# A change to a kernel

A Trainium2 kernel in raw Bass. Each change is traced through the code before it is run; then its result is given, and at the end why.

## The inputs

The reference program's inputs, by name, type and shape:

~~~text
x: float32 [16, 256, 256]
ctx_1024: float32 [16, 256, 256]
L0_attn_in_proj_w: float32 [256, 544]
L0_attn_conv_w: float32 [4, 1, 544]
L0_attn_conv_b: float32 [544]
L0_attn_theta: float32 [1, 1, 32, 8, 4]
L0_attn_decay_slopes: float32 [28]
L0_attn_anchor_slopes: float32 [4]
L0_attn_score_scale: float32 [32]
L0_attn_deriv_logits: float32 [3]
L0_attn_norm_scale: float32 [64]
L0_attn_W_re: float32 [32, 8]
L0_attn_W_im: float32 [32, 8]
L0_attn_out_proj_w: float32 [256, 256]
L0_xattn_Wq: float32 [256, 256]
L0_xattn_bq: float32 [256]
L0_xattn_Wk: float32 [256, 256]
L0_xattn_bk: float32 [256]
L0_xattn_Wv: float32 [256, 256]
L0_xattn_bv: float32 [256]
L0_xattn_Wo: float32 [256, 256]
L0_xattn_bo: float32 [256]
L0_ffn_W_Q: float32 [256, 256]
L0_ffn_W_K: float32 [256, 256]
L0_ffn_W_O: float32 [256, 256]
L0_ffn_W_inv: float32 [256, 256]
L0_ffn_V_fwd: float32 [8, 256, 64]
L0_ffn_W_fwd: float32 [8, 256, 64]
L0_ffn_U_fwd: float32 [8, 256, 64]
L0_ffn_b_fwd: float32 [8, 256]
L0_ffn_V_inv: float32 [8, 256, 64]
L0_ffn_W_inv_exp: float32 [8, 256, 64]
L0_ffn_U_inv: float32 [8, 256, 64]
L0_ffn_b_inv: float32 [8, 256]
L0_ffn_router_w1: float32 [256, 256]
L0_ffn_router_b1: float32 [256]
L0_ffn_router_w2: float32 [8, 256]
L0_ffn_router_b2: float32 [8]
L0_ffn_alpha_bi: float32 []
L0_ffn_expert_bias: float32 [8]
~~~

## The kernel

This version passes the check below. Parts that the changes do not touch are left out, as marked.

~~~python
import concourse.bass as bass
from concourse import mybir
from contextlib import ExitStack
import math
import numpy as np
F32 = mybir.dt.float32
F32R = mybir.dt.float32r
BF16 = mybir.dt.bfloat16
I32 = mybir.dt.int32
ALU = mybir.AluOpType
ACT = mybir.ActivationFunctionType
AX = mybir.AxisListType
P = 128
B, L, D = 16, 256, 256
AT_CORR, AT_TOPK, AT_WEIGHTS, AT_APPLY, AT_BACK = 2, 3, 5, 5, 7
SEQ = 2
T = SEQ * L
NCHUNK = B // SEQ
NQ = T // P
DT = D // P
# ... lines 21 to 25 left out
KEXP, R = 8, 64
NJ = 2 * KEXP * R // P
# ... lines 28 to 31 left out
WIDTHS = dict(ident=P, heads=2 * HEADS, headm=8, pos=L, rn=2, m0=2, sign=2, alpha=1, own=1, scores=6, slope=1, deriv=8,
              taps=NZ * TAPS, conv_b=NZ, theta=2 * M, y=2 * M * HD, scale=2 * M)
COLUMN = {}
C_END = 0
for _name, _width in WIDTHS.items():
# ... lines 37 to 56 stand in the diff
    return [(kind, n) for n in over for kind in kinds.split()]
LAYER_NORM = each("res", range(2)) + each("stats aggr", range(NQ))
NORM = each("norm", range(NQ))
Z_ORDER = [0, 1, 2, 3]
PE_A = Steps("pe_a", ["zs"] + each("z", Z_ORDER) + each("pe", range(2))
             + each("y", range(M)) + ["S"] + each("fe out", range(2)))
VEC_A = Steps("vec_a", [("tap", j, t) for j in Z_ORDER for t in (2, 1, 0)] + [("stap", t) for t in (2, 1, 0)]
              + ["clip", "expo", "plow", "den", "guard", "w", "wd", "flow"]
              + each("p2 g gf y", range(2)) + each("frac mom scan", range(UNITS))
              + [] + LAYER_NORM)
ACT_A = Steps("act_a", each("silu p1", range(2)) + ["zs", "exp", "phigh", "e", "ln", "f", "fhigh"]
              + each("z", Z_ORDER) + each("turns abs cos sin sq", range(UNITS)) + NORM)
POOL_A = Steps("pool_a", each("rstd", range(4)))
SPEC = ["qa", "qb", "ka", "kb", "va", "vb"]
PE_B = Steps("pe_b", each("xf cf out", range(2)) + ["ot"] + SPEC + ["corr", "wt", "wf"])
ACT_B = Steps("act_b", each("xf cf", range(2)) + ["ot"] + SPEC + ["exp", "wt"] + NORM)
# ... lines 73 to 79 stand in the diff
POOL_C = Steps("pool_c", each("rstd", range(8)))
VEC_C = Steps("vec_c", ["cum", "max", "sub", "sum", "inv", "weight", "hi", "r1", "mid", "r2", "lo"]
              + each("cw prod", range(NJ)) + LAYER_NORM)
BANK_A = {("zs",): 2, ("z", 0): 1, ("out", 0): 0, ("out", 1): 0, ("z", 1): 0, ("pe", 0): 2, ("pe", 1): 2,
          ("z", 2): 1, ("z", 3): 0, ("Y", 0): 2, ("Y", 1): 0, ("S",): 1, ("fe", 0): 1, ("fe", 1): 1}
H = P // 2
def halves(h):
    return [(0, 0), (1, 3)] if h == 0 else [(0, 1), (1, 2)]
BANK_B = {("cf", 0): 3, ("cf", 1): 4, ("xf", 0): 3, ("xf", 1): 4, ("qa",): 3, ("qb",): 4, ("ka",): 3,
          ("kb",): 4, ("va",): 3, ("vb",): 4, ("corr",): 3, ("wt",): 4, ("wf",): 3, ("ot", 0): 4,
# ... lines 90 to 92 left out
for _j in range(NJ):
# ... lines 94 to 96 left out
for _j in range(1, NJ, 2):
# ... lines 98 to 103 left out
def before(banks, i, group):
    order = list(banks)
    mine = [g for g in order if banks[g] == banks[group]]
# ... lines 107 to 110 left out
def bank_z(i, j):
    return 4 + j if is_first(i) and j >= 2 else BANK_A[("z", j)]
def staged(step):
    def run(i, *which):
        if i is not None:
            step(i, *which)
    return run
def is_first(i):
    return isinstance(i, int) and i == 0
def decoder_kernel(nc, x, ctx_in, out_proj, wq, bq, wk, bk, wv, bv, wo, bo, f_q, f_k, f_ot, f_invt, v_fwd,
                   w_fwd, u_fwd, v_inv, w_inv, u_inv, r_w1t, r_b1, r_b2, alpha, ebias,
                   consts, r_w2t, b_both, in_proj, x_t, dft, idft, expand, select, out):
    ctx = ExitStack()
    with ctx:
        def sb(name, shape, dt=F32):
            return ctx.enter_context(nc.sbuf_tensor(name, shape, dt))
        def sem(name):
            return ctx.enter_context(nc.semaphore(name))
        ctx.enter_context(nc.allow_non_contiguous_dma("small weights, once"))
        cst = sb("cst", [P, C_END])
        def column(name):
            return cst[:, COLUMN[name]]
        ident = column("ident")
        hsel = column("heads").rearrange("p (h k) -> p h k", h=2)
# ... lines 135 to 140 left out
        dl = column("deriv")
# ... lines 142 to 151 left out
        wopj = sb("wopj", [P, DT, D])
# ... lines 153 to 157 left out
        wqs, wks, wvs, wos = (sb(n, [P, DT, D]) for n in ("wqs", "wks", "wvs", "wos"))
        bsel = sb("bsel", [P, 2, P], BF16)
        brow = sb("brow", [P, 3, D], BF16)
        fdft = sb("fdft", [P, 2, L])
        fidft = sb("fidft", [P, 2, L])
        mv = sb("mv", [P, DT, 2, KEXP * R])
        mw = sb("mw", [P, DT, 2, KEXP * R])
        mr = sb("mr", [P, DT, 2, D])
        up = sb("up", [P, NJ, D])
        bp = sb("bp", [P, D])
        bp3 = sb("bp3", [P, PARTS, D], BF16)
        identb = sb("identb", [P, P], BF16)
        w2t = sb("w2t", [P, DT, 32])
        fold2 = sb("fold2", [P, H])
        negi = sb("negi", [SEQ * XH, SEQ * XH])
        rb1 = sb("rb1", [P, DT])
        rb2 = sb("rb2", [P, 2])
        acol = sb("acol", [P, 2])
        half_ = sb("half_", [P, NQ])
        eps_ = sb("eps_", [P, NQ])
        seen = sb("seen", [P, 3])
# ... lines 179 to 207 left out
        prod = sb("prod", [P, NJ, T])
        hT = prod[:, 0:4, :]
        xs_c = prod[:, 4:6, :].rearrange("p t (h d) -> p (t h) d", d=D)
        lg = sb("lg", [P, NQ * 2, KEXP])
# ... lines 212 to 215 left out
        lr = sb("lr", [P, NQ * 2, KEXP])
# ... lines 217 to 221 left out
        fq = spec[:, 0, :].rearrange("p (t n) -> p t n", t=DT)
        fk = spec[:, 1, :].rearrange("p (t n) -> p t n", t=DT)
        raw_v = [prod[:, 2 * n:2 * n + 2, :] for n in range(4)]
        raw_u = [qkv[:, 2 * n:2 * n + 2, :] for n in range(2)]
        fot = qkv[:, 5, :].rearrange("p (t n) -> p t n", t=DT)
        fit = x2t[:, 0, :].rearrange("p (t n) -> p t n", t=DT)
        frt = x2t[:, 1, :].rearrange("p (t n) -> p t n", t=DT)
        nqt = cum[:, 0, :].rearrange("p (t n) -> p t n", t=DT)
        nkt = cum[:, 1, :].rearrange("p (t n) -> p t n", t=DT)
        selraw = cs[:, :, :].rearrange("p a (b n) -> p (a b) n", n=P)
        bt = x2[:, 2, :].rearrange("p (t n) -> p t n", t=DT)
        c32t = x1[0:NS, 1, 0:16]
        spread_raw = acc[:, 0, :, :].rearrange("p a n -> p (a n)")[:, 0:SEQ * (D + P)].rearrange("p (b n) -> p b n", b=SEQ)
        bqk = cor[0:1, 0:2, :]
        borow, bvo = cor[0:1, 2, :], cor[0:1, 3, :]
        bmid = cor[0:1, 3:5, :].rearrange("p a n -> p (a n)").bitcast(BF16)[:, 0:3 * D].rearrange("p (a n) -> p a n", a=3)
        bvcol = lg[:, 0, 0:DT]
        ps = ctx.enter_context(nc.psum_tensor("ps", [P, 8, T], F32))
        for steps in (PE_A, ACT_A, VEC_A, POOL_A, PE_B, ACT_B, VEC_B, POOL_B, PE_C, ACT_C, VEC_C, POOL_C):
# ... lines 241 to 247 stand in the diff
        made, folded, zeroed = sem("made"), sem("folded"), sem("zeroed")
        parts, placed = sem("parts"), sem("placed")
        block = ctx.enter_context(nc.Block())
        def tok(ap, i):
            return ap[i * SEQ:(i + 1) * SEQ] if isinstance(i, int) else ap[bass.ds(i * SEQ, SEQ)]
        def rows(ap, i):
# ... lines 254 to 279 stand in the diff
            sp.dma_start(xt[0][:, :, :], x_t[0]).then_inc(xa_in[0], 16)
            sp.dma_start(win[:, :, :], in_proj.rearrange("(t p) n -> p t n", p=P)).then_inc(w_attn, 16)
            def load_x(i):
                if i > 1:
                    sp.wait_ge(*PE_A.at(i - 2, "zs"))
                    sp.wait_ge(*PE_A.at(i - 2, "z", 3))
                sp.dma_start(xt[i % 2][:, :, :], x_t[i]).then_inc(xa_in[i % 2], 16)
            def load_residual(i):
                if not is_first(i):
                    sp.wait_ge(*PE_B.at(i - 1, "xf", 1))
                sp.dma_start(xs_a[:, :, :], rows(x, i)).then_inc(xr_in, 16)
            def load_ctx(i):
                if not is_first(i):
                    sp.wait_ge(*PE_B.at(i - 1, "cf", 1))
                sp.dma_start(cin[:, :, :], rows(ctx_in, i)).then_inc(ctx_loaded, 16)
# ... lines 295 to 307 stand in the diff
            load_ctx(1)
            load_residual(1)
            load_residual(2)
            load_ctx(2)
            store(0, 0)
# ... lines 313 to 315 left out
            load_ctx(3)
# ... lines 317 to 321 left out
            load_ctx(4)
# ... lines 323 to 325 left out
            load_ctx(5)
            load_ctx(6)
# ... lines 328 to 334 left out
            load_ctx(7)
            store(5, 0)
            store(5, 1)
            store(6, 0)
            store(6, 1)
# ... lines 340 to 348 stand in the diff
        @block.tensor
        def _(pe):
            mm = nc.tensor.matmul
            def product(dst, lhs, rhs):
                for t in range(DT):
                    last = mm(dst, lhs(t), rhs(t), start=(t == 0), stop=(t == DT - 1))
                return last
# ... lines 356 to 365 stand in the diff
                    last = product(o[0:1, 0:D], lambda r: bvcol[:, r:r + 1], lambda r: wos[:, r, :])
                elif kind in ("nq", "nk"):
                    w = fq if kind == "nq" else fk
                    last = product(o[:, 0:D], lambda r: fit[:, r, t * P:(t + 1) * P], lambda r: w[:, r, :])
                elif kind in ("mv", "mw", "mr"):
                    br = name[1]
                    if name == ("mv", 1, 0):
                        pe.wait_ge(folded, FOLD.index(("nk", 1)) + 1)
                    lhs, rhs = {"mv": ((fq, nqt), (raw_v[0], raw_v[2])), "mw": ((fk, nkt), (raw_v[1], raw_v[3])),
                                "mr": ((fq, nqt), (frt, frt))}[kind]
                    last = product(o[:, 0:D if kind == "mr" else KEXP * R],
                                   lambda r: lhs[br][:, r, t * P:(t + 1) * P], lambda r: rhs[br][:, r, :])
                elif kind == "up":
                    u, c = raw_u[t // 4], (t % 4) * P
                    last = product(o[:, 0:D], lambda r: u[:, r, c:c + P], lambda r: fot[:, r, :])
                else:
                    last = product(o[:, 0:D], lambda r: bt[:, r, :], lambda r: fot[:, r, :])
                last.then_inc(made, 1)
            def free_a(i, *name):
# ... lines 385 to 387 left out
                kind, *n = prev
                if kind == "zs":
                    pe.wait_ge(*VEC_A.at(i, "stap", 0))
                elif kind == "z":
                    pe.wait_ge(*VEC_A.at(i, "tap", n[0], 0))
                elif kind == "S":
                    pe.wait_ge(*VEC_A.at(i, "wd"))
                else:
                    pe.wait_ge(*VEC_A.at(i, {"pe": "g", "fe": "gf", "Y": "y", "out": "res"}[kind], n[0]))
                return ps[:, BANK_A[name], :]
            def free_b(i, *name):
# ... lines 399 to 401 left out
                if prev[0] in ("corr", "out"):
                    pe.wait_ge(*VEC_B.at(i, *(prev if prev[0] == "corr" else ("res", prev[1]))))
                elif prev[0] == "ot":
                    pe.wait_ge(*VEC_B.at(i, "ot", 1))
                elif prev[0] == "wf":
                    pe.wait_ge(*VEC_B.at(i, "w3"))
# ... lines 408 to 410 left out
            def free_c(i, *name):
# ... lines 412 to 417 left out
                elif is_first(i) or bank < 5:
                    if is_first(i) and bank > 5:
# ... lines 420 to 435 left out
            def a_scores(i):
                o = free_a(i, "zs")
                pe.wait_ge(xa_in[i % 2], 16 * (i // 2) + 16)
                if is_first(i):
                    pe.wait_ge(w_small, 16)
                    pe.wait_ge(w_attn, 16)
# ... lines 442 to 446 left out
            def spread_heads(o, spread):
                for b in range(SEQ):
                    last = mm(o[:, b * L:(b + 1) * L], spread[:, b, :], pair[:, :], start=True, stop=True)
                return last
            @staged
            def a_spread(i, h):
                o = free_a(i, "pe", h)
                if is_first(i) and h == 0:
# ... lines 455 to 459 left out
            def a_project(i, j):
                o = ps[:, bank_z(i, j), :] if is_first(i) and j >= 2 else free_a(i, "z", j)
# ... lines 462 to 466 left out
            def a_sums(i, m):
                if is_first(i) and m == 0:
                    pe.wait_ge(zeroed, SHAPED)
# ... lines 470 to 474 left out
                for c in range(2):
                    for h in range(2):
                        for r in range(2):
                            src, dst = slice(r * H, (r + 1) * H), slice((r ^ h) * H, ((r ^ h) + 1) * H)
                            last = mm(ps[dst, BANK_A[("Y", r)], :], wy[src, 1 - c, m, :], sc[src, (2 * m + h) % 4, c, :],
# ... lines 480 to 494 left out
                o = free_a(i, "fe", h)
                pe.wait_ge(*VEC_A.at(i, "flow"))
                pe.wait_ge(*ACT_A.at(i, "fhigh"))
                spread_heads(o, psel[:, :, h * P:(h + 1) * P]).then_inc(*PE_A.tick("fe", h))
# ... lines 499 to 504 stand in the diff
                        last = mm(o[:, (q % 2) * D:(q % 2 + 1) * D], zc[:, 2 + t, q * P:(q + 1) * P],
                                  wopj[:, t, :], start=(t == 0), stop=(t == DT - 1))
                last.then_inc(*PE_A.tick("out", n))
# ... lines 508 to 513 stand in the diff
                    d = o[:, b * L:(b + 1) * L].rearrange("p (a h k) -> p h a k", a=2, h=2)
                    for h in range(2):
                        last = mm(d[:, h, :, :], src[:, h, b, t * P:(t + 1) * P],
                                  fdft[:, 0, :].rearrange("p (a h k) -> p h a k", a=2, h=2)[:, h, :, :], start=True, stop=True)
                last.then_inc(*PE_B.tick(name, t))
            @staged
            def b_spectrum(i, name):
                k = SPEC.index(name)
                o = free_b(i, name)
                first = 0 if name[0] == "q" else 2
                w = {"q": wqs, "k": wks, "v": wvs}[name[0]]
                pe.wait_ge(*ACT_B.at(i, "xf" if first == 0 else "cf", 1))
                biased = name in ("qa", "ka")
                for b in range(SEQ):
                    for t in range(DT):
                        c = b * L + (k % 2) * P
                        last = mm(o[:, b * D:(b + 1) * D], spec[:, first + t, c:c + P], w[:, t, :],
# ... lines 531 to 535 left out
            def b_corr(i):
                o = free_b(i, "corr")
                pe.wait_ge(*VEC_B.at(i, "cb2"))
                for part in range(2):
                    last = mm(o[0:BH, 0:L], cspec[:, part, :], fidft[:, part, :], start=(part == 0), stop=(part == 1))
                last.then_inc(*PE_B.tick("corr"))
            @staged
            def b_wt(i):
                o = free_b(i, "wt")
                pe.wait_ge(*VEC_B.at(i, "wn"))
# ... lines 546 to 550 left out
            def b_wf(i):
                o = free_b(i, "wf")
                pe.wait_ge(*ACT_B.at(i, "wt"))
                for part in range(2):
                    for h in range(2):
                        last = mm(o[:, part * BH:(part + 1) * BH], fdft[:, h, part * P:(part + 1) * P], wtt[:, h, :],
# ... lines 557 to 559 left out
            def b_back(i):
                bank = [free_b(i, "ot", r) for r in range(2)]
                pe.wait_ge(*VEC_B.at(i, "o"))
                for t in range(DT):
                    for b in range(SEQ):
                        at = slice((t * SEQ + b) * P, (t * SEQ + b + 1) * P)
                        for part in range(2):
                            for half in range(2):
                                for r in range(2):
                                    src = slice(r * H, (r + 1) * H)
# ... lines 570 to 651 left out
            def c_out(i, n):
                o = ps[:, bank_c(i)[("out", n)], :] if is_last(i) else free_c(i, "out", n)
                pe.wait_ge(*VEC_C.at(i, "prod", NJ - 1))
                if is_first(i):
                    pe.wait_ge(placed, 16 * PARTS)
                for q in range(2 * n, 2 * n + 2):
                    for j in (range(NJ - 1, NJ) if is_last(i) else range(NJ)):
# ... lines 659 to 703 left out
            a_spread(1, 1)
            a_project(1, 2)
            a_project(1, 3)
            fold(21)
            fold(22)
# ... lines 709 to 716 stand in the diff
            b_transform(0, "xf", 1)
            b_spectrum(0, "qa")
            b_spectrum(0, "qb")
            a_sums(1, 0)
            b_spectrum(0, "ka")
# ... lines 722 to 1234 left out
        def _(act):
# ... lines 1236 to 1243 left out
            act.wait_ge(chain, 2)
            A(c32t[:, 9:10], c32t[:, 8:9], ACT.Exp).then_inc(act_s, 1)
            act.wait_ge(chain, 4)
            A(dl[:, 4:7], dl[:, 0:3], ACT.Exp).then_inc(act_s, 1)
            act.wait_ge(chain, 5)
# ... lines 1249 to 1251 left out
            def fold(k):
                name, o = FOLD[k], ps[:, fold_bank(FOLD[k]), :]
                kind, t = name[0], name[-1]
                act.wait_ge(made, k + 1)
                if kind in ("mv", "mw", "mr"):
                    w = D if kind == "mr" else KEXP * R
                    dst, src = {"mv": mv, "mw": mw, "mr": mr}[kind][:, t, name[1], :], o[:, 0:w]
                elif kind == "up":
                    dst, src = up[:, t, :], o[:, 0:D]
                elif kind == "bp":
                    act.wait_ge(zeroed, 4)
                    dst, src = bp[:, :], o[:, 0:D]
                elif kind == "bo":
                    dst, src = bvo, o[0:1, 0:D]
                else:
                    dst, src = {"nq": nqt, "nk": nkt}[kind][:, t, :], o[:, 0:D]
                if name == ("up", 0):
                    act.wait_ge(ready, 2)
                if kind == "up" and t >= NJ // 2:
                    A(dst, src, ACT.Identity, scale=acol[:, 0:1]).then_inc(folded, 1)
                elif kind == "bp":
                    A(dst, src, ACT.Identity, scale=acol[:, 1:2]).then_inc(folded, 1)
                else:
                    A(dst, src, ACT.Copy).then_inc(folded, 1)
# ... lines 1276 to 1286 left out
            def a_scores(i):
                act.wait_ge(*PE_A.at(i, "zs"))
                if is_first(i):
                    act.wait_ge(ready, 1)
# ... lines 1291 to 1348 left out
            def a_squares(i, u):
                act.wait_ge(*VEC_A.at(i, "scan", u))
                m, h = divmod(u, 2)
                if m == 0:
                    dst = acc[:, h, :, :]
                    if not is_first(i):
                        act.wait_ge(*PE_A.at(i - 1, "S"))
                else:
                    dst = sq[:, h, :, :]
# ... lines 1358 to 1372 left out
            def b_transform(i, name, t):
                first = 2 if name == "cf" else 0
# ... lines 1375 to 1378 left out
                A(spec[:, first + t, :], ps[:, BANK_B[(name, t)], :], ACT.Copy).then_inc(*ACT_B.tick(name, t))
# ... lines 1380 to 1387 left out
            def b_exp(i):
                tables(EXP_LN)
                act.wait_ge(*VEC_B.at(i, "negmax"))
# ... lines 1391 to 1418 left out
            def c_logits(i):
# ... lines 1420 to 1422 left out
                A(lgT[:, :], ps[:, bank_c(i)[("logit",)], :], ACT.Identity, bias=rb2[:, 0:1]).then_inc(*ACT_C.tick("logit"))
# ... lines 1424 to 1430 left out
            def c_tile(i, j):
# ... lines 1432 to 1434 left out
                elif not is_first(i):
                    act.wait_ge(*VEC_C.at(i - 1, "prod", NJ - 2 + j))
# ... lines 1437 to 2047 left out
        def _(pool):
            G = nc.gpsimd
            for t in (rb2[:, :], bp[:, :], wcols[:, :, :], bsel[:, :, :], brow[:, :, :]):
                G.memset(t, 0.0).then_inc(zeroed, 1)
            G.memset(mask[:, :], 1.0).then_inc(zeroed, 1)
            pool.wait_ge(zeroed, 6)
            G.memset(mask[:, :].rearrange("p (s l) -> p s l", l=L)[:, :, 0:1], 0.0).then_inc(zeroed, 1)
            pool.wait_ge(w_small, 16)
            G.tensor_tensor(yraw, yraw, scale.unsqueeze(2).broadcast_to([P, 2 * M, HD]), ALU.mult).then_inc(zeroed, 1)
            pool.wait_ge(zeroed, 8)
            for c in range(2):
                for m in range(M):
                    G.tensor_tensor(wy[:, c, m, :].rearrange("p (k n) -> p k n", n=HD),
                                    yraw[:, c * M + m, :].unsqueeze(1).broadcast_to([P, H // HD, HD]),
                                    headm.unsqueeze(2).broadcast_to([P, H // HD, HD]), ALU.mult).then_inc(zeroed, 1)
            G.tensor_tensor(fold2[:, :], ident[:, 0:H], ident[:, H:P], ALU.add).then_inc(zeroed, 1)
            G.tensor_tensor(negi[:, :], ident[0:BH, BH:2 * BH], ident[0:BH, 0:BH], ALU.subtract).then_inc(zeroed, 1)
            def bias_parts():
                pool.wait_ge(ready, 2)
                pool.wait_ge(folded, len(FOLD))
                for n in range(PARTS):
                    if n:
                        pool.wait_ge(parts, 2 * n - 1)
                        G.tensor_tensor(bp[:, :], bp[:, :], bp3[:, n - 1, :], ALU.subtract).then_inc(parts, 1)
                        pool.wait_ge(parts, 2 * n)
                    G.tensor_copy(bp3[:, n, :], bp[:, :]).then_inc(parts, 1)
# ... lines 2074 to 2077 left out
            def c_rstd(i, n):
                q, sums = slice(2 * n, 2 * n + 2), rs[2]
                pool.wait_ge(*VEC_C.at(i, "aggr", 2 * n + 1))
                G.tensor_tensor(sums[:, 0, q], mvr[2][:, q, 1], eps_[:, q], ALU.add).then_inc(*POOL_C.tick("rstd", 4 * n))
# ... lines 2082 to 2087 left out
            def rstd(i, k, VEC, OWN):
                pool.wait_ge(*VEC.at(i, "aggr", NQ - 1))
                G.tensor_tensor(rs[k][:, 0, :], mvr[k][:, :, 1], eps_[:, :], ALU.add).then_inc(*OWN.tick("rstd", 0))
# ... lines 2091 to 2096 left out
            def a_accumulate(i, u):
# ... lines 2098 to 2103 left out
                G.dma_start(acc[:, h, :, :], sq[:, h, :, :], accum_op=ALU.add).then_inc(added[h], 16)
# ... lines 2105 to 2186 left out
        def _(dve):
            V = nc.vector
            TS, TT, STT = V.tensor_scalar, V.tensor_tensor, V.scalar_tensor_tensor
            count = [0]
            def link(ins):
                ins.then_inc(chain, 1)
                count[0] += 1
                dve.wait_ge(chain, count[0])
# ... lines 2195 to 2199 left out
            dve.wait_ge(w_small, 16)
            link(TS(c32t[:, 12:13], slope, -1.0, None, ALU.mult))
            link(TT(c32t[:, 8:9], slope, c32t[:, 12:13], ALU.min))
            link(V.tensor_reduce(dl[:, 3:4], dl[:, 0:3], AX.X, ALU.max))
            link(TS(dl[:, 0:3], dl[:, 0:3], dl[:, 3:4], None, ALU.subtract))
            dve.wait_ge(act_s, 1)
            link(TS(u1, e, 1.0, None, ALU.add))
            link(TS(c32t[:, 12:13], u1, 1.0, None, ALU.subtract))
            link(TS(c32t[:, 13:14], u1, 1.0, None, ALU.is_equal))
            link(TT(c32t[:, 12:13], c32t[:, 12:13], c32t[:, 13:14], ALU.add))
            link(V.reciprocal(c32t[:, 12:13], c32t[:, 12:13]))
            dve.wait_ge(act_s, 3)
            link(TT(c32t[:, 14:15], c32t[:, 11:12], c32t[:, 13:14], ALU.add))
            link(TT(c32t[:, 14:15], c32t[:, 14:15], e, ALU.mult))
            link(TT(c32t[:, 14:15], c32t[:, 14:15], c32t[:, 12:13], ALU.mult))
            link(TS(c32t[:, 15:16], slope, 0.0, None, ALU.max))
            link(TT(c32t[:, 6:7], c32t[:, 14:15], c32t[:, 15:16], ALU.add))
            link(TT(c32t[:, 12:13], c32t[:, 6:7], sgn, ALU.mult))
            link(TT(c32t[:, 13:14], c32t[:, 6:7], off, ALU.mult))
            link(TS(lt[:, :], pos[0:NS, :], c32t[:, 12:13], c32t[:, 13:14], ALU.mult, ALU.add))
            link(TS(thn, thn, 1.0 / (2.0 * math.pi), None, ALU.mult))
            dve.wait_ge(act_s, 2)
            link(V.tensor_reduce(dl[:, 3:4], dl[:, 4:7], AX.X, ALU.add))
            link(V.reciprocal(dl[:, 3:4], dl[:, 3:4]))
            link(TS(dw[:, 0:3], dl[:, 4:7], dl[:, 3:4], None, ALU.mult))
# ... lines 2225 to 2233 stand in the diff
                for r in (0, 32, 64):
# ... lines 2235 to 2241 stand in the diff
                link(TT(bias, bias, brow[0:1, :, :], ALU.subtract))
                link(V.tensor_copy(bmid, bias))
                link(V.tensor_copy(brow[32:33, :, :], bmid))
# ... lines 2245 to 2256 stand in the diff
                z = ps[:, bank_z(i, j), :].rearrange("p (b l) -> p b l", b=SEQ)
                if tap == 2:
                    dve.wait_ge(*ACT_A.at(i, "z", j))
                else:
                    dve.wait_ge(*VEC_A.at(i, "tap", j, tap + 1))
                STT(o[:, :, s:L], z[:, :, 0:L - s], cw[:, j, tap:tap + 1], o[:, :, s:L], ALU.mult, ALU.add)\
# ... lines 2263 to 2268 left out
            def a_scores(i):
                z = ps[0:NS, BANK_A[("zs",)], 0:L]
                for tap in (2, 1, 0):
# ... lines 2272 to 2276 left out
                    STT(zs[:, n:L], z[:, 0:L - n], sw[:, tap:tap + 1], zs[:, n:L], ALU.mult, ALU.add)\
                        .then_inc(*VEC_A.tick("stap", tap))
                dve.wait_ge(*VEC_A.at(i, "stap", 0))
                TS(zs[:, :], zs[:, :], sw[:, 5:6], 20.0, ALU.mult, ALU.min).then_inc(*VEC_A.tick("clip"))
                dve.wait_ge(*VEC_A.at(i, "clip"))
                STT(zs[:, :], zs[:, :], -20.0, lt[:, :], ALU.max, ALU.add).then_inc(*VEC_A.tick("expo"))
            @staged
            def a_split(i):
# ... lines 2285 to 2287 left out
                TT(pair[NS:2 * NS, :], zs[:, :], pair[0:NS, :].bitcast(F32), ALU.subtract)\
                    .then_inc(*VEC_A.tick("plow"))
            @staged
            def a_den(i):
# ... lines 2292 to 2295 left out
                V.tensor_tensor_scan(den[:, :], mask[0:NS, 1:2].broadcast_to([NS, L]), zs[:, :], 0.0, ALU.mult, ALU.add)\
                    .then_inc(*VEC_A.tick("den"))
                dve.wait_ge(*VEC_A.at(i, "den"))
                TS(den[:, :], den[:, :], 1e-4, None, ALU.max).then_inc(*VEC_A.tick("guard"))
            @staged
            def a_fraction(i, u):
                m, h = divmod(u, 2)
                dve.wait_ge(*ACT_A.at(i, "turns", u))
                STT(frac[:, u % 2, :], zc[:, h, :], thn[:, h, m:m + 1], kturn[:, u % 2, :], ALU.mult, ALU.subtract)\
# ... lines 2305 to 2328 left out
            def a_weight(i):
                dve.wait_ge(*PE_A.at(i, "S"))
                dve.wait_ge(*ACT_A.at(i, "e"))
                TT(den[:, :], ps[0:NS, BANK_A[("S",)], 0:L], den[:, :], ALU.add).then_inc(*VEC_A.tick("w"))
                dve.wait_ge(*VEC_A.at(i, "w"))
                TT(den[:, :], ps[NS:2 * NS, BANK_A[("S",)], 0:L], den[:, :], ALU.add).then_inc(*VEC_A.tick("wd"))
# ... lines 2335 to 2371 left out
            def b_fold(i, name):
                if name == "cf":
                    dve.wait_ge(ctx_loaded, 16 * i + 16)
                    TT(ch[:, 1, :, :], ch[:, 0, :, :], ch[:, 1, :, :], ALU.subtract).then_inc(*VEC_B.tick("fold", 0))
                    dve.wait_ge(*VEC_B.at(i, "fold", 0))
                    STT(ch[:, 0, :, :], ch[:, 0, :, :], 2.0, ch[:, 1, :, :], ALU.mult, ALU.subtract).then_inc(*VEC_B.tick("fold", 1))
                else:
                    x = x1[:, :, :].rearrange("p (b h) d -> p h b d", h=2)
                    dve.wait_ge(*ACT_A.at(i, "norm", NQ - 1))
                    TT(xh[:, 0, :, :], x[:, 0, :, :], x[:, 1, :, :], ALU.add).then_inc(*VEC_B.tick("fold", 2))
                    TT(xh[:, 1, :, :], x[:, 0, :, :], x[:, 1, :, :], ALU.subtract).then_inc(*VEC_B.tick("fold", 3))
# ... lines 2383 to 2390 left out
            def b_heads(i):
# ... lines 2392 to 2396 left out
                STT(cspec[:, 0, :], bb_, m0, aa, ALU.mult, ALU.add).then_inc(*VEC_B.tick("ca"))
                TT(cspec[:, 2, :], ba, ab, ALU.subtract).then_inc(*VEC_B.tick("cb0"))
                TS(cspec[:, 3, :], bb_, m1, None, ALU.mult).then_inc(*VEC_B.tick("cb1"))
# ... lines 2400 to 2403 left out
            def b_topk(i):
                c, top = cor[:, 0, :], sm[:, 0:8]
                above, equal, order = cor[:, 1, :], cor[:, 2, :], cor[:, 3, :]
                dve.wait_ge(*PE_B.at(i, "corr"))
                TS(c, ps[0:BH, BANK_B[("corr",)], 0:L], 1.0 / XD, None, ALU.mult).then_inc(*VEC_B.tick("corr"))
                dve.wait_ge(*VEC_B.at(i, "corr"))
                V.tensor_copy(sm[:, 12:13], cor[:, 0, 0:1])
                V.max(top, c).then_inc(*VEC_B.tick("top"))
                dve.wait_ge(*VEC_B.at(i, "top"))
                TS(sm[:, 8:9], sm[:, 0:1], -1.0, None, ALU.mult).then_inc(*VEC_B.tick("negmax"))
                kth = sm[:, TOPK - 1:TOPK]
                TS(above, c, kth, None, ALU.is_gt, ALU.add, accum_out=sm[:, 9:10]).then_inc(*VEC_B.tick("above"))
                TS(equal, c, kth, None, ALU.is_equal).then_inc(*VEC_B.tick("equal"))
                dve.wait_ge(*VEC_B.at(i, "equal"))
                V.tensor_tensor_scan(order, mask[0:BH, 1:2].broadcast_to([BH, L]), equal, 0.0, ALU.mult, ALU.add)\
                    .then_inc(*VEC_B.tick("order"))
                dve.wait_ge(*VEC_B.at(i, "order"))
                TS(order, order, sm[:, 9:10], float(TOPK), ALU.add, ALU.is_le).then_inc(*VEC_B.tick("first"))
                dve.wait_ge(*VEC_B.at(i, "first"))
                TT(order, order, equal, ALU.mult).then_inc(*VEC_B.tick("also"))
                dve.wait_ge(*VEC_B.at(i, "also"))
                TT(above, above, order, ALU.add).then_inc(*VEC_B.tick("keep"))
            @staged
            def b_weight(i):
                above = cor[:, 1, :]
                dve.wait_ge(*VEC_B.at(i, "keep"))
                dve.wait_ge(*ACT_B.at(i, "exp"))
                STT(cor[:, 2, :], cor[:, 4, :], 1.0, above, ALU.mult, ALU.mult, accum_out=sm[:, 10:11])\
                    .then_inc(*VEC_B.tick("weight"))
                dve.wait_ge(*VEC_B.at(i, "weight"))
                V.reciprocal(sm[:, 11:12], sm[:, 10:11]).then_inc(*VEC_B.tick("inv"))
                dve.wait_ge(*VEC_B.at(i, "inv"))
                TS(cor[:, 0, :], cor[:, 2, :], sm[:, 11:12], None, ALU.mult).then_inc(*VEC_B.tick("wn"))
            @staged
            def b_apply(i):
                dve.wait_ge(*PE_B.at(i, "wf"))
                wa, wb = (ps[:, BANK_B[("wf",)], n * BH:(n + 1) * BH] for n in range(2))
                V.tensor_copy(wspec[:, 0, :], wa).then_inc(*VEC_B.tick("ws", 0))
                TS(wspec[:, 1, :], wb, m0, None, ALU.mult).then_inc(*VEC_B.tick("ws", 1))
                TS(wspec[:, 2, :], wb, m0, -1.0, ALU.mult, ALU.mult).then_inc(*VEC_B.tick("ws", 2))
                TS(cspec[:, 2, :], wb, m1, None, ALU.mult).then_inc(*VEC_B.tick("w3a"))
                dve.wait_ge(*VEC_B.at(i, "w3a"))
                STT(wspec[:, 3, :], wa, m0, cspec[:, 2, :], ALU.mult, ALU.add).then_inc(*VEC_B.tick("w3"))
            @staged
            def b_mix(i):
                dve.wait_ge(*VEC_B.at(i, "w3"))
# ... lines 2450 to 2455 left out
                dve.wait_ge(*VEC_B.at(i, "ob"))
                s4 = spec[:, :, :].rearrange("p (a b) t -> p a b t", b=2)
                TT(qkv[:, 0:2, :], s4[:, :, 0, :], s4[:, :, 1, :], ALU.add).then_inc(*VEC_B.tick("o"))
            @staged
            def b_back(i):
# ... lines 2461 to 2463 left out
                TT(whole[:, :, :, 0, :], even, odd, ALU.add).then_inc(*VEC_B.tick("ot", 0))
                TT(whole[:, :, :, 1, :], even, odd, ALU.subtract).then_inc(*VEC_B.tick("ot", 1))
# ... lines 2466 to 2475 left out
            def c_cum(i):
                dve.wait_ge(*ACT_C.at(i, "xT", 1))
                if not is_first(i):
                    dve.wait_ge(*PE_C.at(i - 1, "c", NJ - 1))
# ... lines 2480 to 2492 left out
            def c_normalise(i):
                n = NQ * 2
                dve.wait_ge(*ACT_C.at(i, "exp"))
                V.tensor_reduce(ls[:, 1, :], lg[:, :, :], AX.X, ALU.add).then_inc(*VEC_C.tick("sum"))
                dve.wait_ge(*VEC_C.at(i, "sum"))
                V.reciprocal(ls[:, 1, :], ls[:, 1, :]).then_inc(*VEC_C.tick("inv"))
                dve.wait_ge(*VEC_C.at(i, "inv"))
                TT(lg[:, :, :], lg[:, :, :], ls[:, 1, :].unsqueeze(2).broadcast_to([P, n, KEXP]), ALU.mult)\
                    .then_inc(*VEC_C.tick("weight"))
            @staged
            def c_split(i):
                w = lg[:, :, :].rearrange("p (q b) k -> p q (b k)", b=2)
                rest = lr[:, :, :].rearrange("p (q b) k -> p q (b k)", b=2)
# ... lines 2506 to 2508 left out
                def copies(ap, n):
                    return ap.unsqueeze(2).broadcast_to([P, NQ, n, 2 * KEXP])
                dve.wait_ge(*VEC_C.at(i, "weight"))
                if not is_first(i):
# ... lines 2513 to 2515 left out
                TT(rest, w, hi, ALU.subtract).then_inc(*VEC_C.tick("r1"))
                dve.wait_ge(*VEC_C.at(i, "r1"))
                V.tensor_copy(pairs[:, :, :, 1, :], copies(rest, 3)).then_inc(*VEC_C.tick("mid"))
                dve.wait_ge(*VEC_C.at(i, "mid"))
                TT(rest, rest, mid, ALU.subtract).then_inc(*VEC_C.tick("r2"))
                dve.wait_ge(*VEC_C.at(i, "r2"))
                V.tensor_copy(lows, copies(rest, 2)).then_inc(*VEC_C.tick("lo"))
# ... lines 2523 to 2528 left out
            def c_prod(i, j):
                dve.wait_ge(*VEC_C.at(i, "cw", j))
                dve.wait_ge(*PE_C.at(i, "x", j))
                if j == 4 and not is_first(i):
# ... lines 2533 to 2536 left out
            def c_residual(i, n):
                dve.wait_ge(*PE_C.at(i, "out", n))
                for q in range(2):
                    o = x2[:, 2 * n + q, :]
                    ins = STT(o, ps[:, bank_c(i)[("out", n)], q * D:(q + 1) * D], rn[:, q:q + 1], o, ALU.mult, ALU.add)
# ... lines 2542 to 2544 left out
                V.tensor_copy(seen[:, 2:3], st[2][:, 2 * n, 0:1])
                for q in range(2 * n, 2 * n + 2):
                    V.bn_aggr(mvr[2][:, q, :], st[2][:, q, :]).then_inc(*VEC_C.tick("aggr", q))
            a_scores(0)
            a_conv(0, 0)
# ... lines 2550 to 2555 stand in the diff
            a_poly(0, 1)
            a_moments(0, 0)
            a_fraction(0, 2)
            a_scan(0, 0)
# ... lines 2560 to 2572 left out
            a_scan(0, 4)
            a_moments(0, 5)
            a_fraction(0, 7)
            a_scan(0, 5)
            a_moments(0, 6)
# ... lines 2578 to 2584 stand in the diff
            a_heads(0, 0)
            a_heads(0, 1)
            a_scores(1)
            a_residual(0, 0)
            a_residual(0, 1)
# ... lines 2590 to 2595 left out
            a_fraction(1, 1)
            a_poly(1, 0)
            a_poly(1, 1)
            a_moments(1, 0)
            a_fraction(1, 2)
# ... lines 2601 to 2606 stand in the diff
            a_moments(1, 2)
            a_fraction(1, 4)
            a_scan(1, 2)
            a_moments(1, 3)
# ... lines 2611 to 3125 left out
def arrangement():
    first = np.arange(H)
    return np.concatenate([first, 3 * H + first, H + np.arange(P), np.arange(D, 2 * D)])
def packed(given):
# ... lines 3130 to 3139 left out
    put("heads", heads.reshape(P, -1))
    anchored = p % HEADS >= HEADS - ANCHORS
    put("sign", np.stack([np.where(anchored, -1.0, 1.0), np.where(anchored, 0.0, -(L - 1.0))], 1))
    put("alpha", (p % (2 * KEXP) < KEXP)[:, None])
# ... lines 3144 to 3148 left out
    conv_w, conv_b = given.pop("L0_attn_conv_w")[:, 0, :], given.pop("L0_attn_conv_b")
    scores = np.concatenate([conv_w[:, 2 * D:], conv_b[None, 2 * D:], given.pop("L0_attn_score_scale").reshape(1, -1)])
    slopes = np.concatenate([given.pop("L0_attn_decay_slopes").reshape(-1), given.pop("L0_attn_anchor_slopes").reshape(-1)])
    put("scores", np.tile(scores.T, (P // HEADS, 1)))
    put("slope", np.tile(slopes, P // HEADS)[:, None])
    put("deriv", np.pad(given.pop("L0_attn_deriv_logits").reshape(1, 3), ((0, 0), (0, 5))))
    place = arrangement()
    put("taps", conv_w[:, place].reshape(TAPS, NZ, P).transpose(2, 1, 0).reshape(P, -1))
    put("conv_b", conv_b[place].reshape(NZ, P).T)
    angles = given.pop("L0_attn_theta").reshape(D, M)
    put("theta", angles[place[0:D]].reshape(2, P, M).transpose(1, 0, 2).reshape(P, -1))
    y = np.stack([given.pop("L0_attn_W_re").reshape(HD, M * HD), given.pop("L0_attn_W_im").reshape(HD, M * HD)], 1)
    put("y", np.tile(y.reshape(HD, -1), (P // HD, 1)))
    norm = given.pop("L0_attn_norm_scale").reshape(2, HD, M).transpose(1, 0, 2)
    put("scale", np.tile(norm.reshape(HD, -1), (P // HD, 1)))
    columns = given.pop("L0_attn_in_proj_w")
# ... lines 3165 to 3170 stand in the diff
def shape_constants():
    p = np.arange(P)
    order = np.concatenate([np.arange(0, P, 2), np.arange(1, P, 2)])
    t, f = np.arange(L)[:, None], order[None, :]
    ang = 2.0 * np.pi * ((t * f) % L) / L
    fwd = np.concatenate([np.cos(ang), np.sin(ang)], 1)
    fwd[:, P] = (-1.0) ** np.arange(L)
    scale = np.where(order == 0, 1.0, 2.0)[:, None] / L
    inv = np.stack([fwd[:, 0:P].T * scale, fwd[:, P:].T * scale])
    e = np.zeros((P, SEQ, D), np.float32)
    s = np.zeros((P, NJ, P), np.float32)
# ... lines 3182 to 3184 left out
    for j in range(NJ):
        for low, high in ((0, 32), (96, 112)):
            s[low:high, j, :] = np.arange(low, high)[:, None] % (2 * KEXP) == 2 * j + p[None, :] // R
    return {"dft": fwd.astype(np.float32), "idft": inv.astype(np.float32), "expand": e, "select": s}
_INS = ['x', 'ctx_1024', 'L0_attn_in_proj_w', 'L0_attn_conv_w', 'L0_attn_conv_b', 'L0_attn_theta',
# ... lines 3190 to 3196 left out
def kernel(**inputs):
# ... lines 3198 to 3201 left out
    given = {name: np.ascontiguousarray(inputs[name]) for name in _INS}
    given['L0_ffn_alpha_bi'] = given['L0_ffn_alpha_bi'].reshape(1)
    given.update(packed(given))
    given.update(shape_constants())
    for name, a in given.items():
        arrays[f"in_{name}_dram"] = a
        args.append(nc.dram_tensor(f"in_{name}_dram", a.shape, mybir.dt.from_np(a.dtype), kind="ExternalInput").ap())
    args.append(nc.dram_tensor("out_0_dram", (B, L, D), F32, kind="ExternalOutput").ap())
# ... lines 3210 to 3212 left out
~~~

## The check

Each version is built for the chip and then run in the instruction-level simulator with its race detector on. The run must end, and the outputs must be finite and agree with the reference within bounds. A version can fail by a data race, a semaphore race, a deadlock, NaN or inf, wrong values, a read of memory that it has not written, or a refusal by the build. The simulator fills memory that was never written with NaN and refuses most reads of bytes that still belong to an earlier tile.

## Change 1, to the kernel above

~~~diff
--- before.py
+++ after.py
@@ -37,20 +37,26 @@
     COLUMN[_name] = slice(C_END, C_END + _width)
     C_END += _width
 class Steps:
-    def __init__(self, prefix, names):
+    def __init__(self, prefix, names, chains=()):
         self.prefix, self.order = prefix, {}
+        self.chain = {kind: chain.split()[0] for chain in chains for kind in chain.split()[1:]}
         for n in names:
             kind, *which = n if isinstance(n, tuple) else (n,)
-            self.order.setdefault(kind, []).append(tuple(which))
+            kind, which = self.place(kind, which)
+            self.order.setdefault(kind, []).append(which)
+    def place(self, kind, which):
+        return (self.chain[kind], (kind, *which)) if kind in self.chain else (kind, tuple(which))
     def semaphores(self, sem):
         self.sem = {kind: sem(f"{self.prefix}_{kind}") for kind in self.order}
         self.next = dict.fromkeys(self.order, 0)
     def tick(self, kind, *which):
+        kind, which = self.place(kind, which)
         order = self.order[kind]
         assert order[self.next[kind] % len(order)] == which, (self.prefix, kind, which)
         self.next[kind] += 1
         return self.sem[kind], 1
     def at(self, i, kind, *which):
+        kind, which = self.place(kind, which)
         order = self.order[kind]
         return self.sem[kind], i * len(order) + order.index(which) + 1
 def each(kinds, over):
@@ -73,7 +79,8 @@
 POOL_B = Steps("pool_b", each("rstd", range(4)))
 VEC_B = Steps("vec_b", each("fold", range(4)) + each("ot", range(2)) + each("pr", range(3)) + ["heads", "ca", "cb0", "cb1", "cb2", "corr", "top", "negmax",
                         "above", "equal", "order", "first", "also", "keep", "weight", "inv", "wn",
-                        ("ws", 0), ("ws", 1), ("ws", 2), "w3a", "w3", "oa", "ob", "o"] + LAYER_NORM)
+                        ("ws", 0), ("ws", 1), ("ws", 2), "w3a", "w3", "oa", "ob", "o"] + LAYER_NORM,
+              ("topk corr top negmax above equal order first also keep weight inv wn", "spread ws w3a w3", "mix oa ob o"))
 PE_C = Steps("pe_c", each("xT out", range(2)) + each("h", range(4)) + ["logit", "lt", "wT"] + each("w c x", range(NJ))
              + each("last", range(NJ - 1)))
 ACT_C = Steps("act_c", each("xT", range(2)) + each("h", range(4)) + ["logit", "exp", "wT"] + each("c", range(NJ)) + NORM)
@@ -241,7 +248,7 @@
             steps.semaphores(sem)
         xr_in, ctx_loaded, stored = (sem(n) for n in ("xr_in", "ctx_loaded", "stored"))
         xa_in = [sem(f"xa_in{n}") for n in range(2)]
-        w_small, w_attn, w_x, w_raw = (sem(n) for n in ("w_small", "w_attn", "w_x", "w_raw"))
+        w_small, w_attn = (sem(n) for n in ("w_small", "w_attn"))
         w_spread, act_s, chain = (sem(n) for n in ("w_spread", "act_s", "chain"))
         added = [sem(f"pool_a_add{h}") for h in range(2)]
         ready = sem("ready")
@@ -254,26 +261,28 @@
             return tok(ap, i).rearrange("b (h p) d -> p (b h) d", p=P)
         def bb(ap, shape):
             return ap.broadcast_to(shape)
-        LOADS_X, LOADS_RAW = [], []
-        for dst, src in ((wqs, wq), (wks, wk), (wvs, wv), (wos, wo)):
-            LOADS_X += [(dst[:, :, :], src.rearrange("(t p) n -> p t n", p=P))]
-        LOADS_X += [(wopj[:, :, :], out_proj.rearrange("(t p) n -> p t n", p=P)),
-                    (fdft[:, :, :], dft.rearrange("(t p) n -> p t n", p=P)),
-                    (fidft[:, :, :], idft.rearrange("t p n -> p t n")),
-                    (borow, bo.rearrange("(a n) -> a n", a=1)), (bvcol, bv.rearrange("(t p) -> p t", p=P))]
-        for n, src in enumerate((bq, bk)):
-            LOADS_X += [(bqk[:, n, :], src.rearrange("(a n) -> a n", a=1))]
-        for dst, src in ((fq, f_q), (fk, f_k), (fot, f_ot), (fit, f_invt), (frt, r_w1t),
-                         (w2t[:, :, :], r_w2t), (bt, b_both)):
-            LOADS_RAW += [(dst, src.rearrange("(t p) n -> p t n", p=P))]
-        for dst, src in list(zip(raw_v, (v_fwd, w_fwd, w_inv, v_inv))) + list(zip(raw_u, (u_fwd, u_inv))):
-            for t in range(DT):
-                LOADS_RAW += [(dst[:, t, :].rearrange("p (k r) -> p k r", k=KEXP),
-                               src[:, t * P:(t + 1) * P, :].rearrange("k p r -> p k r"))]
-        LOADS_RAW += [(selraw, select), (rb1[:, :], r_b1.rearrange("(t p) -> p t", p=P)),
-                      (rb2[0:KEXP, 0:1], r_b2.rearrange("(p a) -> p a", a=1)), (rb2[32:32 + KEXP, 0:1], r_b2.rearrange("(p a) -> p a", a=1)),
-                      (rb2[0:KEXP, 1:2], ebias.rearrange("(p a) -> p a", a=1)), (rb2[32:32 + KEXP, 1:2], ebias.rearrange("(p a) -> p a", a=1)),
-                      (acol[:, 0:1], alpha.rearrange("(a n) -> a n", a=1).broadcast_to([P, 1]))]
+        def table(ap):
+            return ap.rearrange("(t p) n -> p t n", p=P)
+        def row(ap):
+            return ap.rearrange("(a n) -> a n", a=1)
+        LOADS = {
+            "turn": [(fq, table(f_q)), (fit, table(f_invt)), (fk, table(f_k))],
+            "v": [(raw_v[0], table(v_fwd)), (raw_v[2], table(w_inv))],
+            "w": [(raw_v[1], table(w_fwd)), (raw_v[3], table(v_inv))],
+            "r": [(frt, table(r_w1t)), (w2t[:, :, :], table(r_w2t))],
+            "u": [(fot, table(f_ot)), (raw_u[0], table(u_fwd)), (raw_u[1], table(u_inv)), (bt, table(b_both)),
+                  (acol[:, 0:1], row(alpha).broadcast_to([P, 1]))],
+            "out": [(wopj[:, :, :], table(out_proj)), (wos[:, :, :], table(wo)), (bvcol, bv.rearrange("(t p) -> p t", p=P))],
+            "x": [(fdft[:, :, :], table(dft)), (wks[:, :, :], table(wk)), (wvs[:, :, :], table(wv)),
+                  (wqs[:, :, :], table(wq)), (fidft[:, :, :], idft.rearrange("t p n -> p t n"))],
+            "rest": [(borow, row(bo)), (bqk[:, 0, :], row(bq)), (bqk[:, 1, :], row(bk)), (selraw, select),
+                     (rb1[:, :], r_b1.rearrange("(t p) -> p t", p=P))]
+                    + [(rb2[n:n + KEXP, c:c + 1], src.rearrange("(p a) -> p a", a=1))
+                       for c, src in ((0, r_b2), (1, ebias)) for n in (0, 32)],
+        }
+        loaded_w = {part: sem(f"w_{part}") for part in LOADS}
+        def all_of(part):
+            return loaded_w[part], 16 * len(LOADS[part])
         @block.sync
         def _(sp):
             sp.dma_start(cst[:, :], consts).then_inc(w_small, 16)
@@ -295,13 +304,21 @@
             def store(i, n):
                 sp.wait_ge(*ACT_C.at(i, "norm", 2 * n + 1))
                 sp.dma_start(rows(out, i)[:, 2 * n:2 * n + 2, :], xs_c[:, 2 * n:2 * n + 2, :]).then_inc(stored, 16)
+            def load_weights(part):
+                if part == "rest":
+                    sp.wait_ge(zeroed, 5)
+                for dst, src in LOADS[part]:
+                    sp.dma_start(dst, src).then_inc(loaded_w[part], 16)
+            load_weights("turn")
+            load_weights("v")
+            load_weights("w")
+            load_weights("r")
+            load_weights("u")
+            load_ctx(0)
+            load_weights("out")
+            load_weights("x")
             load_residual(0)
-            for dst, src in LOADS_X:
-                sp.dma_start(dst, src).then_inc(w_x, 16)
-            load_ctx(0)
-            sp.wait_ge(zeroed, 5)
-            for dst, src in LOADS_RAW:
-                sp.dma_start(dst, src).then_inc(w_raw, 16)
+            load_weights("rest")
             load_x(1)
             load_x(2)
             load_x(3)
@@ -340,9 +357,10 @@
             store(7, 0)
             store(7, 1)
             sp.wait_ge(stored, 32 * NCHUNK)
-        FOLD = ([("bo", 0)] + [(m, t) for m in ("nq", "nk") for t in range(DT)]
+        FOLD = ([(m, t) for m in ("nq", "nk") for t in range(DT)]
                 + [(m, br, t) for m in ("mv", "mw", "mr") for br in range(2) for t in range(DT)]
-                + [("up", j) for j in range(NJ)] + [("bp", 0)])
+                + [("up", j) for j in range(NJ)] + [("bp", 0), ("bo", 0)])
+        FOLD_PART = {"nq": "turn", "nk": "turn", "mv": "v", "mw": "w", "mr": "r", "up": "u", "bp": "u", "bo": "out"}
         FOLD_BANKS = 3
         def fold_bank(name):
             return 3 + FOLD.index(name) % FOLD_BANKS
@@ -356,10 +374,8 @@
             def fold(k):
                 name, o = FOLD[k], ps[:, fold_bank(FOLD[k]), :]
                 kind, t = name[0], name[-1]
-                if k == 0:
-                    pe.wait_ge(w_x, 16 * len(LOADS_X))
-                if k == 1:
-                    pe.wait_ge(w_raw, 16 * len(LOADS_RAW))
+                if k == 0 or FOLD_PART[kind] != FOLD_PART[FOLD[k - 1][0]]:
+                    pe.wait_ge(*all_of(FOLD_PART[kind]))
                 if k >= FOLD_BANKS:
                     pe.wait_ge(folded, k - FOLD_BANKS + 1)
                 if kind == "bo":
@@ -499,6 +515,8 @@
             @staged
             def a_out(i, n):
                 pe.wait_ge(*VEC_A.at(i, "y", 1))
+                if is_first(i) and n == 0:
+                    pe.wait_ge(*all_of("out"))
                 o = free_a(i, "out", n)
                 for q in range(2 * n, 2 * n + 2):
                     for t in range(DT):
@@ -508,6 +526,10 @@
             @staged
             def b_transform(i, name, t):
                 src = ch if name == "cf" else xh
+                if is_first(i) and name == "cf" and t == 0:
+                    pe.wait_ge(folded, len(FOLD))
+                    pe.wait_ge(ready, 3)
+                    pe.wait_ge(*all_of("x"))
                 pe.wait_ge(*VEC_B.at(i, "fold", 1 if name == "cf" else 3))
                 o = free_b(i, name, t)
                 for b in range(SEQ):
@@ -709,8 +731,6 @@
             fold(23)
             fold(24)
             fold(25)
-            pe.wait_ge(folded, len(FOLD))
-            pe.wait_ge(ready, 2)
             b_transform(0, "cf", 0)
             b_transform(0, "cf", 1)
             b_transform(0, "xf", 0)
@@ -2225,9 +2245,16 @@
             link(TS(dw[:, 2:3], dw[:, 2:3], -1.0, None, ALU.mult))
             dve.wait_ge(zeroed, 7)
             V.memset(dw[:, 3:4], 0.0).then_inc(ready, 1)
+            def alphas():
+                dve.wait_ge(*all_of("u"))
+                link(V.memset(acol[:, 1:2], 1.0))
+                link(TS(dl[:, 0:1], column("alpha"), -1.0, 1.0, ALU.mult, ALU.add))
+                link(TS(dl[:, 1:2], acol[:, 0:1], 1.0, None, ALU.subtract))
+                link(TT(dl[:, 2:3], dl[:, 0:1], dl[:, 1:2], ALU.mult))
+                link(TT(acol[:, 1:2], acol[:, 1:2], dl[:, 2:3], ALU.add))
+                V.memset(seen[:, 0:1], 0.0).then_inc(ready, 1)
             def biases():
-                dve.wait_ge(w_x, 16 * len(LOADS_X))
-                dve.wait_ge(w_raw, 16 * len(LOADS_RAW))
+                dve.wait_ge(*all_of("rest"))
                 dve.wait_ge(zeroed, 5)
                 link(V.tensor_copy(sel[:, :, :], selraw))
                 link(V.tensor_copy(identb[:, :], ident))
@@ -2235,7 +2262,7 @@
                     V.memset(bsel[r:r + 1, 0, 0:1], 1.0)
                     link(V.memset(bsel[r:r + 1, 1, :], 1.0))
                 link(TS(bqk, bqk, float(L), None, ALU.mult))
-                dve.wait_ge(folded, 1)
+                dve.wait_ge(folded, len(FOLD))
                 link(TT(borow, borow, bvo, ALU.add))
                 bias = cor[0:1, 0:3, :]
                 link(V.tensor_copy(brow[0:1, :, :], bias))
@@ -2245,12 +2272,7 @@
                 link(TT(bias, bias, bmid, ALU.subtract))
                 link(V.tensor_copy(brow[64:65, :, :], bias))
                 link(TT(rb2[:, 0:1], rb2[:, 0:1], rb2[:, 1:2], ALU.add))
-                link(V.memset(acol[:, 1:2], 1.0))
-                link(TS(dl[:, 0:1], column("alpha"), -1.0, 1.0, ALU.mult, ALU.add))
-                link(TS(dl[:, 1:2], acol[:, 0:1], 1.0, None, ALU.subtract))
-                link(TT(dl[:, 2:3], dl[:, 0:1], dl[:, 1:2], ALU.mult))
-                link(TT(acol[:, 1:2], acol[:, 1:2], dl[:, 2:3], ALU.add))
-                V.memset(seen[:, :], 0.0).then_inc(ready, 1)
+                V.memset(seen[:, 1:3], 0.0).then_inc(ready, 1)
             def a_tap(i, j, tap):
                 s = TAPS - 1 - tap
                 o = zc[:, j, :].rearrange("p (b l) -> p b l", b=SEQ)
@@ -2550,6 +2572,7 @@
             a_split(0)
             a_den(0)
             a_conv(0, 1)
+            alphas()
             a_fraction(0, 0)
             a_fraction(0, 1)
             a_poly(0, 0)
@@ -2578,7 +2601,6 @@
             a_scan(0, 6)
             a_moments(0, 7)
             a_scan(0, 7)
-            biases()
             a_weight(0)
             b_fold(0, "cf")
             a_factor(0)
@@ -2601,6 +2623,7 @@
             a_scan(1, 0)
             a_moments(1, 1)
             a_fraction(1, 3)
+            biases()
             a_scan(1, 1)
             a_conv(1, 2)
             a_conv(1, 3)
@@ -3165,6 +3188,9 @@
     x = given["x"].reshape(NCHUNK, SEQ, L, DT, P).transpose(0, 4, 3, 1, 2).reshape(NCHUNK, P, DT, T)
     for name in ("L0_ffn_W_O", "L0_ffn_W_inv", "L0_ffn_router_w1"):
         given[name] = np.ascontiguousarray(given[name].T)
+    for name in ("V_fwd", "W_fwd", "U_fwd", "V_inv", "W_inv_exp", "U_inv"):
+        experts = given[f"L0_ffn_{name}"]
+        given[f"L0_ffn_{name}"] = np.ascontiguousarray(experts.transpose(1, 0, 2).reshape(D, KEXP * R))
     w2 = np.pad(given.pop("L0_ffn_router_w2").T, ((0, 0), (0, 32 - KEXP)))
     b_both = np.tile(np.concatenate([given.pop("L0_ffn_b_fwd"), given.pop("L0_ffn_b_inv")]).T, (1, P // (2 * KEXP)))
     return {"consts": c, "r_w2t": np.ascontiguousarray(w2), "b_both": np.ascontiguousarray(b_both), "in_proj": np.concatenate([columns[:, place], columns[:, 2 * D:]], 1), "x_t": np.ascontiguousarray(x)}
~~~

### Trace

1. Diff hunks in order.
- `Steps`: optional `chains`; several kinds share one semaphore and count.
- `VEC_B`: chains topk (12 ticks), spread (5), mix (3).
- Semaphores: `w_x`, `w_raw` go; eight `w_<part>` come.
- `LOADS`: eight groups; expert tensors read as 2-D tables.
- SP: new load order; only "rest" waits for `zeroed` 5.
- `FOLD`: "bo" moves from index 0 to 25, so banks shift by one.
- PE `fold`, `a_out`, `b_transform`: waits per part; the separate `folded`/`ready` waits leave the PE program.
- DVE: `alphas()` split out of `biases()`; `ready` now reaches 3; `seen` memset is split; `biases()` moves into chunk 1.
- Host: six expert arrays transposed to `[D, KEXP * R]`.

2. Chains: does every tick come out in the listed order? `place("corr", ())` gives `("topk", ("corr",))`. The topk list is corr 1, top 2, negmax 3, above 4, equal 5, order 6, first 7, also 8, keep 9, weight 10, inv 11, wn 12. `b_topk` ticks corr, top, negmax, above, equal, order, first, also, keep; `b_weight` ticks weight, inv, wn. In chunk 1 "wn" waits for 24, in chunk 7 for 96. `b_apply` ticks ws 0, 1, 2, w3a, w3, five as listed. For mix, `b_mix` shows its wait on "ob" and its tick of "o"; its first lines are left out.

3. Could a merged count be met by the wrong increment? All three chains are incremented by DVE alone. The Trainium skill's PSUM page states that the VectorE queue is strict FIFO, and that engine-attached updates fire on completion. A wait for 5 ("equal") therefore also covers "above" at 4, and is no weaker than the old separate wait. The ACT wait on negmax is 3, still behind that tick. No wait is weakened.

4. Loads by shape. `raw_v[0]` is `prod[:, 0:2, :]`, `[128, 2, 512]`. The host gives `[256, 512]`, and `table` gives `[128, 2, 512]` with column k*64+r, the same layout as the removed `k p r -> p k r`. The pairing v_fwd, w_fwd, w_inv, v_inv to `raw_v` 0, 1, 2, 3 is kept: "v" holds 0 and 2, "w" holds 1 and 3. "rest" has 5 + 4 = 9 transfers, so its wait is 144. Each wait takes a part's full total, as the DMA page requires.

5. Does dropping the `zeroed` wait ahead of most loads race with a Pool memset? Pool memsets rb2, bp, wcols, bsel, brow and mask. Only `rb2` is a DMA destination, and it is in "rest", behind `sp.wait_ge(zeroed, 5)`. Closed by that line. No load ahead of it waits, so SP cannot stall there.

6. Folds, index by index: nq 0-1, nk 2-3, mv 4-7, mw 8-11, mr 12-15, up 16-23, bp 24, bo 25. Waits fall at k = 0 (turn, 48), 4 (v, 32), 8 (w, 32), 12 (r, 32), 16 (u, 80), 25 (out, 48). `("mv", 1, 0)` is k = 6 and waits for `folded` 4, so both nqt and nkt tiles exist. `mr` reads `frt` from "r"; `up` and `bp` read `raw_u`, `fot`, `bt` from "u"; `bo` reads `bvcol`, `wos` from "out". Banks: k = 24 uses 3, k = 25 uses 4; reuse at k waits for `folded` k-2. The B phase takes banks 3 and 4 only after `pe.wait_ge(folded, len(FOLD))`, now inside `b_transform`. Every fold operand is covered.

7. Other PE readers of the old `w_x` set: `wopj` in `a_out` is covered by `all_of("out")`. `fdft`, `wqs`, `wks`, `wvs` and `fidft` are read in B steps, and `b_transform(0, "cf", 0)` stands first with `all_of("x")`. `w2t` is in "r", which PE awaited at k = 12. Later reads follow in PE order.

8. `ready` values: the dw memset gives 1, alphas 2, biases 3. ACT `("up", 0)` and Pool `bias_parts` wait for 2; ACT's folds need `acol`, finished by linked instructions before the tick. `acol[:, 0:1]` itself comes with "u", awaited by DVE in `alphas`, so ACT's scale read is ordered through `ready`. Are rb2, sel, brow and identb now read after only 2? PE takes 3 before the first B transform; the printed users are later B or C steps behind PE. Some ACT wait lines in `c_logits` are left out; its input bank comes from PE after that point.

9. `dl` in `alphas`: ACT's Exp reads `dl[:, 0:3]`, and DVE waited for `act_s` 2 before forming dw, so overwriting `dl[:, 0:1]` is ordered. `seen` column 0 is cleared early and columns 1 and 2 in `biases`; the printed `c_residual` writes column 2, later. Harmless.

10. Scratch in `cor`: `bmid` covers `cor[0:1, 3:5]`, overlapping `bvo`. ACT writes `bvo` at fold 25; DVE waits for `folded` 26, adds bvo into borow under `link`, and only then writes `bmid`. The old wait for 1 would have been too small with "bo" last; the diff raises it. `cor` is next written in `b_topk(0)`, which needs PE's corr, behind `ready` 3.

11. Deadlock question: `biases()` waits for 26 folds, PE waits for `ready` 3. PE's folds 21 to 25 precede `b_transform(0, "cf", 0)`, so there is no PE cycle. PE before them runs `a_spread(1, 1)` and `a_project(1, 2)`, `(1, 3)`. Bank 2 is freed by "g" 0 in chunk 1, which `a_poly(1, 0)` precedes; banks 1 and 0 are freed by taps of z 0 and z 1. `a_fraction` reads `zc[:, h, :]` for h 0 and 1, so those convolutions belong before `biases()`. On ACT, `a_squares(1, 1)` waits for scan 1, which DVE now issues after `biases()`. If ACT issued that square ahead of fold 25, a cycle would close. ACT's call order is left out; the printed lines do not show such a cycle.

12. DVE between the old and new places: `a_weight(0)`, `b_fold(0, "cf")`, the heads and the residual of chunk 0 read none of sel, brow, rb2 or identb in the printed parts. `alphas()` waits only on loads that SP issues unconditionally. No new stall shows there.

13. Weighing: chains, part waits, aliases and the host layout all agree. The riskiest new access is DVE's read of `bvo` in the moved `biases()`, closed by `dve.wait_ge(folded, len(FOLD))`; its residual danger is ACT's unseen order around that wait. The forecast is a pass, with deadlock the leading alternative.

Verdict before the run: it passes the check (chance of passing: 77 in 100).

### Result

The version passed the check.

## Why change 1 passed

A near version deadlocked:

~~~text
DeadlockException: Deadlock detected!
simulate(): machine quiescent with 20 timeline(s) still parked — deadlock:
  core 0 I-298: parked on SemWait { wait: SyncWait { sync_type: semaphore, id: 131, ant_name: Some("vec_a_wd"), wait_mode: sem_ge_imm, wait_value: Some(1), wait_reg: None }, receive_overhead_ns: 12 }
  core 0 I-3611: parked on SemWait { wait: SyncWait { sync_type: semaphore, id: 131, ant_name: Some("vec_a_wd"), wait_mode: sem_ge_imm, wait_value: Some(1), wait_reg: None }, receive_overhead_ns: 8 }
[cut]
~~~

From that version to this one:

~~~diff
--- before.py
+++ after.py
@@ -2602,5 +2602,4 @@
             a_moments(0, 7)
             a_scan(0, 7)
-            biases()
             a_weight(0)
             b_fold(0, "cf")
@@ -2625,4 +2624,5 @@
             a_moments(1, 1)
             a_fraction(1, 3)
+            biases()
             a_scan(1, 1)
             a_conv(1, 2)
~~~

The easiest break was a wait cycle around the moved `biases()`. With "bo" now the last of 26 folds, the call holds `dve.wait_ge(folded, len(FOLD))`, where the old code needed only 1. In the printed PE program the last folds stand after `a_spread(1, 1)`, `a_project(1, 2)` and `a_project(1, 3)`, so PE must first get through the earlier chunk-0 work. That work should include the `"fe"` products, though PE's call lines for them are left out: the first of them reuses bank 1 after `"S"`, and `free_a` then waits with `pe.wait_ge(*VEC_A.at(i, "wd"))`.

In the near version `biases()` stood just before `a_weight(0)`, whose second `TT` ticks `"wd"`. DVE waited for 26 folds, PE waited for `wd`, and the tick stood behind DVE's wait. The message fits: two instructions are parked on `vec_a_wd` at value 1. It does not name engines; I-298 or I-3611 is likely that PE wait.

Here `a_weight(0)` runs first, and `biases()` follows `a_fraction(1, 3)`, after `a_poly(1, 0)`, whose body is left out but which likely ticks the `"g"` that frees bank 2 for the second spread. Separately, `alphas()` gives `ready` 2 early, so ACT's `("up", 0)` fold does not need `biases()`.

The deciding rule comes from the code: a wait must not precede, on its own queue, the tick that its producer needs.

The trace in hindsight. The forecast was right. Step 11 came closest: it listed what PE must finish before the last folds and what DVE has issued by then. It checked only chunk 1, however; the near version's cycle is chunk 0's `wd`. Step 12 named `a_weight(0)` for its operands only, not for its tick.

Step 12 is false in "`alphas()` waits only on loads": each `link` there also waits on `chain`, as in `dve.wait_ge(chain, count[0])`, after its own increment.

Step 11's doubt about ACT's call order rested on left-out lines, as did its placing of the chunk-1 convolutions. The pass settles both for the simulator; a chip run is not run.

To carry over. When a wait is raised to a later count or moved in an in-order program, list everything the producer must pass before that count, across all chunks, and check that each tick it needs is issued ahead of the wait.
